# A change to a kernel

A Trainium2 kernel in raw Bass. Each change is traced through the code before it is run; then its result is given, and at the end why.

## The inputs

From the reference program:

~~~python
kernel_name = 'mk_rec_standalone_d1_rec_r8_82b683'
~~~

The reference program's inputs, by name, type and shape:

~~~text
r_x_num: float32 [512, 13]
r_x_cat: int32 [512, 26]
L0_rec_bias: float32 [1]
L0_rec_w_num: float32 [13, 1]
L0_rec_lin_cat: float32 [26, 12500, 1]
L0_rec_v_num: float32 [13, 64]
L0_rec_v_cat: float32 [26, 12500, 64]
L0_rec_W1: float32 [1677, 1024]
L0_rec_b1: float32 [1024]
L0_rec_W2: float32 [1024, 512]
L0_rec_b2: float32 [512]
L0_rec_W3: float32 [512, 256]
L0_rec_b3: float32 [256]
L0_rec_Wo: float32 [256, 1]
L0_rec_bo: float32 [1]
~~~

## The kernel

This version passes the check below. Parts that the changes do not touch are left out, as marked.

~~~python
from contextlib import ExitStack
from functools import partial
import concourse.bass as bass
from concourse import mybir
P = 128
F32 = mybir.dt.float32
F32R = mybir.dt.float32r
BF16 = mybir.dt.bfloat16
I32 = mybir.dt.int32
U8 = mybir.dt.uint8
ALU = mybir.AluOpType
ACT = mybir.ActivationFunctionType
AX = mybir.AxisListType
NUM = 13
FIELDS, VOCAB, K = 26, 12500, 64
ROW = K + 1
ROW_BYTES = 4 * ROW
BATCH = 512
TILES = BATCH // P
LAST = TILES - 1
H1, H2, H3 = 1024, 512, 256
CHUNKS = FIELDS * K // P
GROUPS = (CHUNKS + 1) // 2
HALF = 512
QUARTER = 256
STACK = 32
NV = K + 2
NW0, NV0, NX0 = 0, H1, H1 + NV
NSEL0 = NX0 + BATCH
NCOLS = NSEL0 + P
NROWS = 16
NPARTS = [slice(0, 544), slice(544, NX0), slice(NX0, NCOLS)]
W1_ITEMS, W2_ITEMS, W3_ITEMS = CHUNKS, (H1 // P) * H2 // H1, (H2 // P) * H3 // H1
ITEMS = W1_ITEMS + W2_ITEMS + W3_ITEMS
RING = 4
BIAS_SLOT = 2
SHARED = W1_ITEMS + 1
SLOTS = 3
LATE_CHUNK = CHUNKS - 2
LATE = [(2, 2 * LATE_CHUNK + 1), (2, 2 * LATE_CHUNK), (3, 2 * LATE_CHUNK + 1)]
LATE_TILES = [2, 3]
SP_SHARE = [P, 80, 96]
SP_ROWS = sum(SP_SHARE)
LATE_ROWS = [(i, p) for i, n in enumerate(SP_SHARE) for p in range(n)]
LATE_ROWS += [(i, p) for i, n in enumerate(SP_SHARE) for p in range(n, P)]
SLOW_ROWS = [3, 5]
ACT_HIGH = [(n // CHUNKS, n % CHUNKS) for n in range(CHUNKS + 4)]
ACT_HIGH += [(t, 0) for t in range(2, TILES)] + [(LAST, CHUNKS - 2), (LAST, CHUNKS - 1)]
DVE_HIGH = [(t, c) for t in range(TILES) for c in range(CHUNKS) if (t, c) not in ACT_HIGH]
LATE_FIELDS = [2 * LATE_CHUNK, 2 * LATE_CHUNK + 1]
def chunks_of(j):
    return 2 * j, min(2 * j + 2, CHUNKS)
def deepfm_kernel(nc, x_cat, late_cat, table, late_tables, numeric, row_consts, bias_rows, weights, out):
    with ExitStack() as ctx:
        def sb(name, shape, dt=F32):
            return ctx.enter_context(nc.sbuf_tensor(name, shape, dt))
        def ps(name, shape):
            return ctx.enter_context(nc.psum_tensor(name, shape, F32))
        def sem(name):
            return ctx.enter_context(nc.semaphore(name))
        cat = sb("cat", [P, TILES, FIELDS], I32)
        field_base = sb("field_base", [P, TILES, FIELDS], I32)
        rows = sb("rows", [P, TILES, FIELDS], I32)
        g = sb("g", [P, CHUNKS + len(LATE_TILES), 2 * ROW])
        late_cols = sb("late_cols", [1, len(LATE_ROWS)], I32)
        ident = sb("ident", [P, P])
        ident_r = sb("ident_r", [P, P], F32R)
        w_hi = sb("w_hi", [P, ITEMS, H1], F32R)
        w_lo = sb("w_lo", [P, ITEMS, H1], F32R)
        raw = sb("raw", [P, RING, H1])
        out_rows = raw[0:LAST, 0, 0:P]
        out_last = raw[0:1, 0, P:2 * P]
        biases = raw[:, BIAS_SLOT, 0:H2 + H3]
        biased3 = raw[:, (BIAS_SLOT + 1) % RING, 0:H3]
        num_r = sb("num_r", [P, NCOLS], F32R)
        consts = sb("consts", [P, H3 + 2])
        v_sq = sb("v_sq", [STACK, 1])
        x_hi = sb("x_hi", [P, SLOTS, P], F32R)
        x_lo = sb("x_lo", [P, SLOTS, P], F32R)
        h1t_hi = sb("h1t_hi", [P, H1 // P, P], F32R)
        h1t_lo = sb("h1t_lo", [P, H1 // P, P], F32R)
        h2t_hi = sb("h2t_hi", [P, H2 // P, P], F32R)
        h2t_lo = sb("h2t_lo", [P, H2 // P, P], F32R)
        junk_sq = sb("junk_sq", [P, 2 * P], BF16)
        junk_h3 = sb("junk_h3", [P, H3], BF16)
        junk_fm = junk_h3[:, 0:K]
        field_sum = sb("field_sum", [P, 2, GROUPS, ROW])
        sq_sum = sb("sq_sum", [P, 2, GROUPS])
        num_terms = sb("num_terms", [P, TILES, NV + 2])
        lin_const = sb("lin_const", [P, 1])
        num_sq_half = sb("num_sq_half", [P, TILES])
        s_vec = sb("s_vec", [P, ROW])
        s_all = sb("s_all", [P, ROW])
        fm_a = sb("fm_a", [P, 1])
        fm_b = sb("fm_b", [P, 1])
        fm_c = sb("fm_c", [P, 1])
        fm = sb("fm", [P, TILES])
        deep = sb("deep", [P, TILES])
        totals = sb("totals", [P, LAST])
        hidden = sb("hidden", [P, NCOLS])
        h1 = hidden[:, 0:H1]
        h2 = hidden[:, H1:H1 + H2]
        x_sq = hidden[0:STACK, NX0:NX0 + BATCH]
        sums_flat = field_sum[:, :, :, :].rearrange("p t j v -> p (t j v)")
        late_wrap = sums_flat[0:1, 0:len(LATE_ROWS)]
        wrap = sums_flat[:, GROUPS * ROW:GROUPS * ROW + TILES * FIELDS]
        acc1 = [ps(f"acc1_{i}", [P, HALF]) for i in range(2)]
        xt_ps = [ps(f"xt_ps{i}", [P, HALF]) for i in range(2)]
        ht_ps = [ps(f"ht_ps{i}", [P, HALF]) for i in range(2)]
        acc2 = ps("acc2", [P, HALF])
        acc3 = ps("acc3", [P, HALF])
        twin_ps = [ht_ps[0], ht_ps[1], acc2]
        act_twins = [ht_ps[1], acc2]
        quarter_ps = [ht_ps[0], ht_ps[1], xt_ps[1], acc1[0]]
        cat_in = [sem(f"cat_in{i}") for i in range(2)]
        late_cat_in = sem("late_cat_in")
        late_step = sem("late_step")
        late_ready = sem("late_ready")
        late_in = [sem(f"late_in{i}") for i in range(len(LATE))]
        late_pool_in = sem("late_pool_in")
        num_in = sem("num_in")
        consts_in = sem("consts_in")
        biases_in = sem("biases_in")
        raw_in = [sem(f"raw_in{i}") for i in range(RING)]
        rows_in = [sem(f"rows_in{c}") for c in range(CHUNKS)]
        base_made = sem("base_made")
        zeros_made = sem("zeros_made")
        num_zeroed = sem("num_zeroed")
        ident_made = sem("ident_made")
        ident_r_made = sem("ident_r_made")
        index_step = sem("index_step")
        rows_ready = sem("rows_ready")
        hi_made = sem("hi_made")
        twin_made = sem("twin_made")
        act_twin_made = sem("act_twin_made")
        lo_made = sem("lo_made")
        num_hi_made = sem("num_hi_made")
        num_lo_made = sem("num_lo_made")
        squares_made = sem("squares_made")
        num_ps = sem("num_ps")
        num_step = sem("num_step")
        xt_done = sem("xt_done")
        xhi_act = sem("xhi_act")
        xhi_dve = sem("xhi_dve")
        xlo_done = sem("xlo_done")
        l1_done = sem("l1_done")
        l1_half0 = sem("l1_half0")
        squared = sem("squared")
        summed = sem("summed")
        relu1a = sem("relu1a")
        relu1b = sem("relu1b")
        h1t_done = sem("h1t_done")
        h1hi_done = sem("h1hi_done")
# ... lines 154 to 161 left out
        fm_step = sem("fm_step")
        fm_done = sem("fm_done")
        acc3_free = sem("acc3_free")
        bias3_added = sem("bias3_added")
        deep_done = sem("deep_done")
        totals_made = sem("totals_made")
        row_turned = sem("row_turned")
        result_done = sem("result_done")
        stored = sem("stored")
        block = ctx.enter_context(nc.Block())
        def quarter(q):
            return slice(q * QUARTER, (q + 1) * QUARTER)
        def xt(n):
            return xt_ps[n % 2][:, 0:P]
        def xt_rows(n, count):
            return xt_ps[n % 2][0:count, P:2 * P]
        def is_late(t, c):
            return t in LATE_TILES and c == LATE_CHUNK
        def slot_of(t, c):
            return CHUNKS + LATE_TILES.index(t) if is_late(t, c) else c
        def slots_of(t, j):
            c0, c1 = chunks_of(j)
            return slice(c0, slot_of(t, c1 - 1) + 1, max(1, slot_of(t, c1 - 1) - c0))
        def embeddings(t, j):
            return g[:, slots_of(t, j), 1:1 + 2 * K]
        def linear(t, j):
            return g[:, slots_of(t, j), 0:2 * ROW:2 * ROW - 1]
        def x_high_made(eng, t, c):
            if (t, c) in ACT_HIGH:
                eng.wait_ge(xhi_act, ACT_HIGH.index((t, c)) + 1)
            else:
                eng.wait_ge(xhi_dve, DVE_HIGH.index((t, c)) + 1)
        def chunk_landed(eng, t, c):
            if is_late(t, c):
                for i, (tile, _) in enumerate(LATE):
                    if tile == t:
                        eng.wait_ge(late_in[i], 16 * P)
                if t == LAST:
                    eng.wait_ge(late_pool_in, 16)
            else:
                eng.wait_ge(rows_in[c], 32 * (t + 1))
        def late_numbers(eng, n0, count):
            numbers = [eng.alloc_register(f"late{n}") for n in range(n0, n0 + count)]
            eng.load(numbers, late_cols[0:1, n0:n0 + count])
            return numbers
        def late_row(eng, n, number):
            i, p = LATE_ROWS[n]
            tile, field = LATE[i]
            a = field % 2
            where = bass.ds(eng.snap(number, donate=True), ROW_BYTES)
            to = g[p:p + 1, CHUNKS + LATE_TILES.index(tile), a * ROW:(a + 1) * ROW]
            eng.dma_start(to.bitcast(U8), late_bytes[field][:, where]).then_inc(late_in[i], 16)
            eng.free_register(number)
        late_bytes = {f: late_tables[f].rearrange("v k -> (v k)").bitcast(U8).rearrange("(a b) -> a b", a=1)
                      for f in LATE_FIELDS}
        @block.sync
        def _(sp):
            by_tile = x_cat.rearrange("(t p) f -> p t f", p=P)
            sp.dma_start(cat[:, 0, :], x_cat[0:P, :]).then_inc(cat_in[0], 16)
            sp.dma_start(late_cols[:, :], late_cat).then_inc(late_cat_in, 16)
            sp.dma_start(raw[:, 0, :], weights[0]).then_inc(raw_in[0], 16)
            sp.dma_start(raw[:, 1, :], weights[1]).then_inc(raw_in[1], 16)
            sp.dma_start(raw[:, 2, :], weights[2]).then_inc(raw_in[2], 16)
            sp.dma_start(cat[:, 1:TILES, :], by_tile[:, 1:TILES, :]).then_inc(cat_in[1], 16)
            sp.dma_start(raw[:, 3, :], weights[3]).then_inc(raw_in[3], 16)
            sp.wait_ge(late_ready, 1)
            for n0 in range(0, SP_ROWS, STACK):
                for k, number in enumerate(late_numbers(sp, n0, min(STACK, SP_ROWS - n0))):
                    late_row(sp, n0 + k, number)
            by_rows = out.rearrange("(t b) o -> t (b o)", b=P)
            sp.wait_ge(result_done, 1)
            sp.dma_start(by_rows[0:LAST, :], out_rows).then_inc(stored, 16)
            sp.wait_ge(result_done, 2)
            sp.dma_start(by_rows[LAST:TILES, :], out_last).then_inc(stored, 16)
            sp.wait_ge(stored, 32)
        @block.gpsimd
        def _(pool):
            pool.iota(field_base[:, :, :], [[0, TILES], [VOCAB, FIELDS]], base=0,
                      channel_multiplier=0).then_inc(base_made, 1)
            pool.memset(ident[:, :], 0.0).then_inc(zeros_made, 1)
            pool.wait_ge(zeros_made, 1)
            pool.affine_select(out=ident[:, :], in_=ident[:, :], compare_op=ALU.not_equal, fill=1.0,
                               base=0, pattern=[[-1, P]], channel_multiplier=1).then_inc(ident_made, 1)
            for t in range(TILES):
                if t < 2:
                    pool.wait_ge(rows_ready, t + 1)
                for c in range(CHUNKS):
                    late = is_late(t, c)
                    if t > 0 and not late:
                        pool.wait_ge(xt_done, (t - 1) * CHUNKS + c + 1)
                        if c % 2 == 0:
                            pool.wait_ge(squared, (t - 1) * GROUPS + c // 2 + 1)
                            pool.wait_ge(summed, 2 * ((t - 1) * GROUPS + c // 2 + 1))
                    for a in range(2):
                        if late and (t, 2 * c + a) in LATE:
                            continue
                        pool.indirect_dma_start(
                            g[:, slot_of(t, c), a * ROW:(a + 1) * ROW], None, table,
                            bass.IndirectOffsetOnAxis(rows[:, t, 2 * c + a:2 * c + a + 1], 0))\
                            .then_inc(late_pool_in if late else rows_in[c], 16)
        @block.scalar
        def _(act):
            def weight(i):
                act.wait_ge(lo_made, 2 * (i - RING + 1))
                act.dma_start(raw[:, i % RING, :], weights[i]).then_inc(raw_in[i % RING], 16)
            def numeric_stacks(k0, k1):
                for k in range(k0, k1):
                    n = NSEL0 if k == 1 else NCOLS
                    act.dma_start(hidden[k * STACK:k * STACK + NROWS, 0:n], numeric[:, 0:n])\
                      .then_inc(num_in, 16)
            def high_part(i):
                act.wait_ge(raw_in[i % RING], 16 * (i // RING + 1))
                act.activation(w_hi[:, i, :], raw[:, i % RING, :], ACT.Copy).then_inc(hi_made, 1)
                if i >= SHARED:
                    act.wait_ge(lo_made, 2 * i - 2)
                    act.activation(act_twins[i % 2][:, :].bitcast(F32R), raw[:, i % RING, HALF:H1], ACT.Copy)\
                       .then_inc(act_twin_made, 1)
            def x_high(t, c):
                n = t * CHUNKS + c
                if n >= SLOTS:
                    act.wait_ge(l1_done, n - SLOTS + 1)
                act.wait_ge(xt_done, n + 1)
                act.activation(x_hi[:, n % SLOTS, :], xt(n), ACT.Copy).then_inc(xhi_act, 1)
            def squares(t, j):
                c0, c1 = chunks_of(j)
                for c in range(c0, c1):
                    chunk_landed(act, t, c)
                if j == 0 and t >= 2:
                    act.wait_ge(fm_done, t - 1)
                if t * GROUPS + j > 0:
                    act.wait_ge(squared, t * GROUPS + j)
                act.activation(junk_sq[:, 0:(c1 - c0) * P], embeddings(t, j), ACT.Square,
                               accum_out=sq_sum[:, t % 2, j:j + 1]).then_inc(squared, 1)
            def numeric_high(part):
                act.wait_ge(num_in, 48)
                act.activation(num_r[:, NPARTS[part]], hidden[:, NPARTS[part]], ACT.Copy)\
                   .then_inc(num_hi_made, 1)
            def numeric_squares():
                act.activation(junk_h3[0:STACK, 0:K], hidden[0:STACK, NV0:NV0 + K], ACT.Square,
                               accum_out=v_sq[:, :]).then_inc(squares_made, 1)
                act.wait_ge(num_hi_made, len(NPARTS))
                act.activation(x_sq, x_sq, ACT.Square).then_inc(squares_made, 1)
            def hidden1_relu(t):
                act.wait_ge(l1_half0, t + 1)
                act.activation(h1[:, 0:HALF], acc1[0][:, :], ACT.Relu).then_inc(relu1a, 1)
            def hidden1_high(t, a):
                act.wait_ge(h1t_done, 2 * t + a + 1)
                act.activation(h1t_hi[:, 4 * a:4 * a + 4, :], ht_ps[a][:, :], ACT.Copy)\
                   .then_inc(h1hi_done, 1)
            def hidden2_high(t):
                act.wait_ge(h2t_done, t + 1)
                act.activation(h2t_hi[:, :, :], ht_ps[0][:, :], ACT.Relu).then_inc(h2hi_done, 1)
            act.wait_ge(ident_made, 1)
            act.activation(ident_r[:, :], ident[:, :], ACT.Copy).then_inc(ident_r_made, 1)
            high_part(0)
            high_part(1)
            for c in range(CHUNKS):
                x_high(0, c)
                weight(c + RING)
                if c + 2 <= W1_ITEMS + 1:
                    high_part(c + 2)
                if c == 4:
                    act.wait_ge(num_zeroed, 1)
                    numeric_stacks(0, 1)
                if c == 5:
                    numeric_stacks(1, 3)
                if c == 6:
                    act.dma_start(consts[:, :], row_consts).then_inc(consts_in, 16)
                if c % 2 or c == CHUNKS - 1:
                    squares(0, c // 2)
                if 7 <= c <= 9:
                    numeric_high(c - 7)
                if c == 10:
                    numeric_squares()
            def numbers_by_act(n0, count):
                return iter(enumerate(late_numbers(act, n0, count), n0))
            def rows_by_act(numbers, count):
                for _ in range(count):
                    n, number = next(numbers)
                    late_row(act, n, number)
            hidden1_relu(0)
            x_high(1, 0)
            weight(17)
            high_part(15)
            x_high(1, 1)
            squares(1, 0)
            high_part(16)
            x_high(1, 2)
            high_part(17)
            x_high(1, 3)
            act.wait_ge(lo_made, 2 * (ITEMS - RING + BIAS_SLOT - ITEMS % RING + 1))
            act.dma_start(biases, bias_rows).then_inc(biases_in, 16)
            squares(1, 1)
            hidden1_high(0, 0)
            hidden1_high(0, 1)
            numbers = numbers_by_act(SP_ROWS, 24)
            squares(1, 2)
            rows_by_act(numbers, 4)
            squares(1, 3)
            hidden2_high(0)
            rows_by_act(numbers, 6)
            squares(1, 4)
            rows_by_act(numbers, 7)
            squares(1, 5)
            rows_by_act(numbers, 7)
            squares(1, 6)
            hidden1_relu(1)
            x_high(2, 0)
            hidden1_high(1, 0)
            hidden1_high(1, 1)
            numbers = numbers_by_act(SP_ROWS + 24, 24)
            squares(2, 0)
            rows_by_act(numbers, 4)
            hidden2_high(1)
            rows_by_act(numbers, 8)
            squares(2, 1)
            rows_by_act(numbers, 8)
            squares(2, 2)
            rows_by_act(numbers, 4)
            squares(2, 3)
            numbers = numbers_by_act(SP_ROWS + 48, 32)
            rows_by_act(numbers, 4)
            squares(2, 4)
            rows_by_act(numbers, 5)
            squares(2, 5)
            rows_by_act(numbers, 5)
            squares(2, 6)
            hidden1_relu(2)
            x_high(3, 0)
            hidden1_high(2, 0)
            hidden1_high(2, 1)
            rows_by_act(numbers, 3)
            squares(3, 0)
            hidden2_high(2)
            rows_by_act(numbers, 5)
            squares(3, 1)
            rows_by_act(numbers, 5)
            squares(3, 2)
            rows_by_act(numbers, 5)
            squares(3, 3)
            squares(3, 4)
            x_high(3, 11)
            squares(3, 5)
            x_high(3, 12)
            squares(3, 6)
            act.wait_ge(l1_half0, TILES)
            for q in range(2):
                act.activation(h1[:, quarter(q)], acc1[0][:, quarter(q)], ACT.Relu).then_inc(relu1a, 1)
            for q in range(4):
                act.wait_ge(h1t_done, 2 * LAST + q + 1)
                act.activation(h1t_hi[:, 2 * q:2 * q + 2, :], quarter_ps[q][:, 0:QUARTER], ACT.Copy)\
                   .then_inc(h1hi_done, 1)
            act.wait_ge(l2_done, TILES)
            act.activation(hidden[:, H1:H1 + QUARTER], acc2[:, 0:QUARTER], ACT.Relu).then_inc(relu2, 1)
            for a in range(2):
                act.wait_ge(h2t_done, TILES + a)
                act.activation(h2t_hi[:, 2 * a:2 * a + 2, :], ht_ps[a][:, 0:2 * P], ACT.Copy)\
                   .then_inc(h2hi_done, 1)
        @block.vector
        def _(dve):
            flat = cat[:, :, :].rearrange("p t f -> p (t f)")
            all_rows = rows[:, :, :].rearrange("p t f -> p (t f)")
            base = field_base[:, :, :].rearrange("p t f -> p (t f)")
            def row_numbers(cols, step):
                dve.tensor_scalar(wrap[:, cols], flat[:, cols], 0.0, float(VOCAB), ALU.is_lt, ALU.mult)\
                   .then_inc(index_step, 1)
                dve.wait_ge(index_step, step + 1)
                dve.scalar_tensor_tensor(wrap[:, cols], flat[:, cols], -float(VOCAB), wrap[:, cols],
                                         ALU.max, ALU.add).then_inc(index_step, 1)
                dve.wait_ge(index_step, step + 2)
                dve.wait_ge(base_made, 1)
                dve.scalar_tensor_tensor(all_rows[:, cols], wrap[:, cols], float(VOCAB - 1), base[:, cols],
                                         ALU.min, ALU.add).then_inc(rows_ready, 1)
            def late_row_numbers():
                dve.wait_ge(late_cat_in, 16)
                dve.tensor_scalar(late_wrap, late_cols[:, :], 0.0, float(VOCAB), ALU.is_lt, ALU.mult)\
                   .then_inc(late_step, 1)
                dve.wait_ge(late_step, 1)
                dve.scalar_tensor_tensor(late_wrap, late_cols[:, :], -float(VOCAB), late_wrap,
                                         ALU.max, ALU.add).then_inc(late_step, 1)
                dve.wait_ge(late_step, 2)
                dve.tensor_scalar(late_cols[:, :], late_wrap, float(VOCAB - 1), float(ROW_BYTES),
                                  ALU.min, ALU.mult).then_inc(late_ready, 1)
            def low_part(d):
                i, cols = d // 2, slice(d % 2 * HALF, (d % 2 + 1) * HALF)
# ... lines 447 to 449 left out
                elif d % 2 == 0:
                    dve.wait_ge(twin_made, 2 * SHARED + i - SHARED + 1)
                    twin = ht_ps[0]
                else:
                    dve.wait_ge(act_twin_made, i - SHARED + 1)
                    twin = act_twins[i % 2]
                dve.tensor_tensor(w_lo[:, i, cols], raw[:, i % RING, cols], twin[:, :],
                                  ALU.subtract).then_inc(lo_made, 1)
            def numeric_low(part, rows_, cols):
                dve.wait_ge(num_hi_made, part + 1)
                tile = num_r[rows_, cols]
                dve.tensor_tensor(tile, hidden[rows_, cols], tile.bitcast(F32), ALU.subtract)\
                   .then_inc(num_lo_made, 1)
            def numeric_terms():
                dve.wait_ge(num_ps, TILES)
                terms = acc3[:, 0:TILES * (NV + 2)].rearrange("p (t v) -> p t v", t=TILES)
                dve.tensor_copy(num_terms[:, :, 0:NV + 1], terms[:, :, 0:NV + 1])\
                   .then_inc(acc3_free, 1)
                dve.wait_ge(consts_in, 16)
                dve.tensor_tensor(lin_const[:, :], consts[:, H3:H3 + 1], consts[:, H3 + 1:H3 + 2],
                                  ALU.add).then_inc(num_step, 1)
                dve.wait_ge(acc3_free, 1)
                dve.wait_ge(num_step, 1)
                dve.tensor_scalar(num_sq_half[:, :], num_terms[:, :, NV], -0.5, lin_const[:, :],
                                  ALU.mult, ALU.add).then_inc(num_step, 1)
                dve.wait_ge(num_step, 2)
                dve.tensor_tensor(num_terms[:, :, K], num_terms[:, :, K], num_sq_half[:, :],
                                  ALU.add).then_inc(num_step, 1)
            def x_low(t, c):
                n = t * CHUNKS + c
                if (t, c) in DVE_HIGH:
                    dve.wait_ge(l1_done, n - SLOTS + 1)
                    dve.wait_ge(xt_done, n + 1)
                    dve.tensor_copy(x_hi[:, n % SLOTS, :], xt(n)).then_inc(xhi_dve, 1)
                x_high_made(dve, t, c)
                dve.tensor_tensor(x_lo[:, n % SLOTS, :], xt(n), x_hi[:, n % SLOTS, :].bitcast(F32),
                                  ALU.subtract).then_inc(xlo_done, 1)
            def sums(t, j):
                for c in range(*chunks_of(j)):
                    chunk_landed(dve, t, c)
                dve.tensor_reduce(field_sum[:, t % 2, j, 0:K],
                                  embeddings(t, j).rearrange("p c (a k) -> p k c a", a=2),
                                  AX.XY, ALU.add).then_inc(summed, 1)
                dve.tensor_reduce(field_sum[:, t % 2, j, K:ROW], linear(t, j), AX.XY, ALU.add)\
                   .then_inc(summed, 1)
            def hidden1_relu(t):
                dve.wait_ge(l1_done, (t + 1) * CHUNKS)
                dve.tensor_scalar(h1[:, HALF:H1], acc1[1][:, :], 0.0, None, ALU.max).then_inc(relu1b, 1)
            def hidden1_low(t, a):
                dve.wait_ge(h1hi_done, 2 * t + a + 1)
                dve.tensor_tensor(h1t_lo[:, 4 * a:4 * a + 4, :],
                                  ht_ps[a][:, :].rearrange("p (c b) -> p c b", b=P),
                                  h1t_hi[:, 4 * a:4 * a + 4, :].bitcast(F32), ALU.subtract)\
                   .then_inc(h1lo_done, 1)
            def hidden2_bias(t):
                dve.wait_ge(l2_done, t + 1)
                dve.wait_ge(biases_in, 16)
                dve.tensor_tensor(h2, acc2[:, :], biases[:, 0:H2], ALU.add).then_inc(relu2, 1)
            def hidden2_low(t):
                dve.wait_ge(h2hi_done, t + 1)
                dve.scalar_tensor_tensor(h2t_lo[:, :, :], ht_ps[0][:, :].rearrange("p (c b) -> p c b", b=P),
                                         0.0, h2t_hi[:, :, :].bitcast(F32), ALU.max, ALU.subtract)\
                   .then_inc(h2lo_done, 1)
            def field_sums(t):
                dve.wait_ge(summed, 2 * (t + 1) * GROUPS)
                dve.tensor_reduce(s_vec[:, :], field_sum[:, t % 2, :, :].rearrange("p j k -> p k j"), AX.X,
                                  ALU.add).then_inc(fm_step, 1)
            def all_sums(t):
                dve.wait_ge(fm_step, 5 * t + 1)
                dve.tensor_tensor(s_all[:, :], s_vec[:, :], num_terms[:, t, 0:ROW], ALU.add)\
                   .then_inc(fm_step, 1)
                dve.wait_ge(squared, (t + 1) * GROUPS)
                dve.tensor_reduce(fm_b[:, :], sq_sum[:, t % 2, :], AX.X, ALU.add).then_inc(fm_step, 1)
            def interactions(t):
                dve.wait_ge(fm_step, 5 * t + 3)
                dve.tensor_tensor_reduce(junk_fm, s_all[:, 0:K], s_all[:, 0:K], 0.5, 0.0,
                                         ALU.mult, ALU.add, fm_a[:, :]).then_inc(fm_step, 1)
                dve.scalar_tensor_tensor(fm_c[:, :], fm_b[:, :], -0.5, s_all[:, K:ROW],
                                         ALU.mult, ALU.add).then_inc(fm_step, 1)
                dve.wait_ge(fm_step, 5 * t + 5)
                dve.tensor_tensor(fm[:, t:t + 1], fm_c[:, :], fm_a[:, :], ALU.add).then_inc(fm_done, 1)
            def deep_sum(t):
                dve.wait_ge(l3_done, t + 1)
                h3 = acc3[:, 0:H3]
                if t < LAST:
                    dve.tensor_tensor(biased3, h3, biases[:, H2:H2 + H3], ALU.add).then_inc(bias3_added, 1)
                    dve.wait_ge(bias3_added, t + 1)
                    h3 = biased3
                dve.scalar_tensor_tensor(junk_h3[:, :], h3, 0.0, consts[:, 0:H3],
                                         ALU.max, ALU.mult, accum_out=deep[:, t:t + 1])\
                   .then_inc(deep_done, 1)
            def first_totals():
                dve.wait_ge(fm_done, LAST)
                dve.wait_ge(deep_done, LAST)
                dve.tensor_tensor(totals[:, :], fm[:, 0:LAST], deep[:, 0:LAST], ALU.add)\
                   .then_inc(totals_made, 1)
            def first_rows(n):
                dve.wait_ge(row_turned, 1)
                dve.tensor_copy(out_rows, xt_rows(n, LAST)).then_inc(result_done, 1)
            def last_row(n):
                dve.wait_ge(row_turned, 2)
                dve.tensor_copy(out_last, xt_rows(n, 1)).then_inc(result_done, 1)
            dve.wait_ge(cat_in[0], 16)
            row_numbers(slice(0, FIELDS), 0)
            late_row_numbers()
            dve.memset(hidden[:, :], 0.0).then_inc(num_zeroed, 1)
            low_part(0)
            low_part(1)
            for c in range(CHUNKS):
                x_low(0, c)
                if c == 2:
                    dve.wait_ge(cat_in[1], 16)
                    row_numbers(slice(FIELDS, TILES * FIELDS), 2)
                low_part(2 * c + 2)
                low_part(2 * c + 3)
# ... lines 565 to 665 left out
        def _(pe):
            halves = [(acc1[a], slice(a * HALF, (a + 1) * HALF)) for a in range(2)]
            pick = num_r[:, NSEL0:NCOLS]
            def twin(i):
                pe.wait_ge(hi_made, i + 1)
                if i >= SHARED:
                    pe.wait_ge(lo_made, 2 * i if i == SHARED else 2 * i - 1)
                    pe.matmul(ht_ps[0][:, :], ident_r[:, :], w_hi[:, i, 0:HALF], start=True, stop=True)\
                        .then_inc(twin_made, 1)
                    return
                for a in range(2):
                    d = 2 * i + a
# ... lines 678 to 681 left out
            def turn_rows(t, c):
                n = t * CHUNKS + c
                if n >= 2:
                    pe.wait_ge(xlo_done, n - 1)
                chunk_landed(pe, t, c)
                pe.transpose(xt(n), g[:, slot_of(t, c), 1:1 + P], ident[:, :]).then_inc(xt_done, 1)
            def first_step(t, turn=None):
                n = t * CHUNKS
                x_high_made(pe, t, 0)
                for a, relu in enumerate((relu1a, relu1b)):
                    acc, w = halves[a]
                    pe.wait_ge(relu, t)
# ... lines 694 to 703 left out
            def layer1_a(t, c):
                n = t * CHUNKS + c
                x_high_made(pe, t, c)
                for acc, w in halves:
                    pe.matmul(acc[:, :], x_hi[:, n % SLOTS, :], w_hi[:, c, w], start=(c == 0), stop=False)
            def layer1_b(t, c):
                n = t * CHUNKS + c
                if t == 0:
                    pe.wait_ge(lo_made, 2 * (c + 1))
                for acc, w in halves:
                    pe.matmul(acc[:, :], x_hi[:, n % SLOTS, :], w_lo[:, c, w], start=False, stop=False)
                pe.wait_ge(xlo_done, n + 1)
                for acc, w in halves:
                    mm = pe.matmul(acc[:, :], x_lo[:, n % SLOTS, :], w_hi[:, c, w], start=False, stop=False)
                mm.then_inc(l1_done, 1)
            def layer1_last(t):
# ... lines 720 to 723 left out
                x_high_made(pe, t, c)
                for a, (acc, w) in enumerate(halves):
                    pe.matmul(acc[:, :], x_hi[:, n % SLOTS, :], w_hi[:, c, w], start=False, stop=False)
                    pe.matmul(acc[:, :], x_hi[:, n % SLOTS, :], w_lo[:, c, w], start=False, stop=False)
                    if a == 0:
                        pe.wait_ge(xlo_done, n + 1)
                    pe.matmul(acc[:, :], x_lo[:, n % SLOTS, :], w_hi[:, c, w], start=False, stop=True)\
                        .then_inc(l1_half0 if a == 0 else l1_done, 1)
            def layer1_numeric(t):
                for acc, w in halves:
                    pe.matmul(acc[:, :], num_r[:, NX0 + t * P:NX0 + (t + 1) * P], num_r[:, w],
                              start=False, stop=False)
            def step(t, c):
                layer1_a(t, c)
                turn_rows(t, c + 1)
                layer1_b(t, c)
            def numeric_terms(t):
                at = t * (NV + 2)
                pe.matmul(acc3[:, at:at + NV], num_r[:, NX0 + t * P:NX0 + (t + 1) * P],
                          num_r[:, NV0:NV0 + NV], start=True, stop=True)
                pe.matmul(acc3[:, at + NV:at + NV + 1], x_sq[:, t * P:(t + 1) * P], v_sq[:, :],
                          start=True, stop=True).then_inc(num_ps, 1)
            def turn_hidden1(t, a):
                pe.wait_ge((relu1a, relu1b)[a], t + 1)
                if t == 0:
                    pe.wait_ge(lo_made, 2 * ITEMS)
                elif a == 0:
                    pe.wait_ge(h2lo_done, t)
                else:
                    pe.wait_ge(h1lo_done, 2 * t)
                for c in range(4):
                    mm = pe.transpose(ht_ps[a][:, c * P:(c + 1) * P],
                                      h1[:, a * HALF + c * P:a * HALF + (c + 1) * P], ident[:, :])
                mm.then_inc(h1t_done, 1)
            def layer2(t, half):
                chunks = [(c, W1_ITEMS + c // 2, slice(c % 2 * H2, (c % 2 + 1) * H2))
                          for c in range(4 * half, 4 * half + 4)]
                if half == 0 and t > 0:
                    pe.wait_ge(relu2, t)
                pe.wait_ge(h1hi_done, 2 * t + half + 1)
# ... lines 764 to 772 left out
            def turn_hidden2(t):
                pe.wait_ge(relu2, t + 1)
                pe.wait_ge(h1lo_done, 2 * t + 1)
                for c in range(4):
                    mm = pe.transpose(ht_ps[0][:, c * P:(c + 1) * P], h2[:, c * P:(c + 1) * P],
                                      ident[:, :])
                mm.then_inc(h2t_done, 1)
            i3 = W1_ITEMS + W2_ITEMS
            def layer3_high(chunks, first=False):
                for c in chunks:
                    w = slice(c * H3, (c + 1) * H3)
                    pe.matmul(acc3[:, 0:H3], h2t_hi[:, c, :], w_hi[:, i3, w], start=(first and c == 0),
                              stop=False)
                    pe.matmul(acc3[:, 0:H3], h2t_hi[:, c, :], w_lo[:, i3, w], start=False, stop=False)
            def layer3_low(chunks, last):
                for c in chunks:
                    mm = pe.matmul(acc3[:, 0:H3], h2t_lo[:, c, :], w_hi[:, i3, c * H3:(c + 1) * H3],
                                   start=False, stop=(last and c == H2 // P - 1))
                return mm
            def layer3(t):
                if t == 0:
                    pe.wait_ge(acc3_free, 1)
                else:
                    pe.wait_ge(deep_done, t)
                pe.wait_ge(h2hi_done, t + 1)
                layer3_high(range(4), True)
                pe.wait_ge(h2lo_done, t + 1)
                layer3_low(range(4), True).then_inc(l3_done, 1)
            def first_rows(n):
                pe.wait_ge(totals_made, 1)
                pe.matmul(xt_rows(n, LAST), totals[:, :], ident[:, :], start=True, stop=True)\
                    .then_inc(row_turned, 1)
            def last_row(n):
                pe.wait_ge(fm_done, TILES)
                pe.matmul(xt_rows(n, 1), fm[:, LAST:TILES], ident[:, :], start=True, stop=False)
                pe.wait_ge(deep_done, TILES)
                pe.matmul(xt_rows(n, 1), deep[:, LAST:TILES], ident[:, :], start=False, stop=True)\
                    .then_inc(row_turned, 1)
# ... lines 811 to 813 left out
            for c in range(CHUNKS - 1):
                twin(c + 1)
                if c + 1 in SLOW_ROWS:
                    layer1_a(0, c)
                    layer1_b(0, c)
                    turn_rows(0, c + 1)
                else:
                    step(0, c)
                if c == CHUNKS - 2:
# ... lines 823 to 856 left out
            for t in range(2, TILES):
# ... lines 858 to 871 left out
                if t == LAST:
# ... lines 873 to 877 left out
                    pe.wait_ge(result_done, 1)
                else:
                    step(t, 7)
                for c in range(8, CHUNKS - 1):
# ... lines 882 to 891 left out
            def part2(c, at):
                i, w0 = W1_ITEMS + c // 2, c % 2 * H2 + at
                return i, slice(w0, w0 + QUARTER)
            def part2_high(chunks, acc, at):
                for c in chunks:
                    i, w = part2(c, at)
                    pe.matmul(acc, h1t_hi[:, c, :], w_hi[:, i, w], start=False, stop=False)
                    pe.matmul(acc, h1t_hi[:, c, :], w_lo[:, i, w], start=False, stop=False)
            def part2_low(chunks, acc, at):
                for c in chunks:
                    i, w = part2(c, at)
                    mm = pe.matmul(acc, h1t_lo[:, c, :], w_hi[:, i, w], start=False,
                                   stop=(c == H1 // P - 1))
                return mm
            def turn_quarter(q):
                for c in range(2):
                    mm = pe.transpose(quarter_ps[q][:, c * P:(c + 1) * P],
                                      h1[:, (2 * q + c) * P:(2 * q + c + 1) * P], ident[:, :])
                mm.then_inc(h1t_done, 1)
# ... lines 911 to 953 left out
def kernel(r_x_num, r_x_cat, L0_rec_bias, L0_rec_w_num, L0_rec_lin_cat, L0_rec_v_num, L0_rec_v_cat,
# ... lines 955 to 961 left out
    v_cat, lin_cat = np.asarray(L0_rec_v_cat), np.asarray(L0_rec_lin_cat)
    table = np.empty((FIELDS, VOCAB, ROW), f32)
    table[0::2, :, 1:], table[0::2, :, :1] = v_cat[0::2], lin_cat[0::2]
    table[1::2, :, :K], table[1::2, :, K:] = v_cat[1::2], lin_cat[1::2]
    table = table.reshape(FIELDS * VOCAB, ROW)
    numeric = np.zeros((NROWS, NCOLS), f32)
    numeric[:NUM, :H1] = W1[:NUM]
# ... lines 969 to 982 left out
    weights = np.concatenate([
        W1[NUM:].reshape(W1_ITEMS, P, H1),
        W2.reshape(W2_ITEMS, 2, P, H2).transpose(0, 2, 1, 3).reshape(W2_ITEMS, P, H1),
        W3.reshape(W3_ITEMS, 4, P, H3).transpose(0, 2, 1, 3).reshape(W3_ITEMS, P, H1)])
    late_at = np.array([(LATE[i][0] * P + p, LATE[i][1]) for i, p in LATE_ROWS])
    late_cat = np.ascontiguousarray(x_cat[late_at[:, 0], late_at[:, 1]]).reshape(1, len(LATE_ROWS))
    by_field = table.reshape(FIELDS, VOCAB, ROW)
    arrays = {"x_cat": x_cat, "late_cat": late_cat, "table": table, "numeric": numeric, "row_consts": row_consts,
              "bias_rows": bias_rows, "weights": weights, **{f"late_table{f}": by_field[f] for f in LATE_FIELDS}}
    nc = bacc.Bacc("TRN2", target_bir_lowering=False, num_devices=1)
    args = {name: nc.dram_tensor(f"in_{name}", a.shape, mybir.dt.from_np(a.dtype), kind="ExternalInput").ap()
            for name, a in arrays.items()}
    out = nc.dram_tensor("out", (BATCH, 1), F32, kind="ExternalOutput").ap()
# ... lines 996 to 998 left out
    r = run_bass_kernel_spmd(nc, [{f"in_{name}": a for name, a in arrays.items()}], core_ids=[0])
    return r.results[0]["out"]
~~~

## The check

Each version is built for the chip and then run in the instruction-level simulator with its race detector on. The run must end, and the outputs must be finite and agree with the reference within bounds. A version can fail by a data race, a semaphore race, a deadlock, NaN or inf, wrong values, a read of memory that it has not written, or a refusal by the build. The simulator fills memory that was never written with NaN and refuses most reads of bytes that still belong to an earlier tile. The race detector takes semaphore waits and drains, with what follows from them, as order. Queue order serves between TensorE's matmuls and transposes, except in the row-tile case below; on another engine it does not order a compute instruction's write after an earlier compute instruction's read, whatever the distance. It also counts as data races, when nothing orders them, two engines on one PSUM bank and 32-partition quadrant, reads included; two matmuls from different row tiles of one tiling mode into one bank and quadrant; and two Pool instructions in which different Q7 cores both read or both write the same 16 partitions, the cores being counted from each operand's start partition. A wait on an engine's compute instruction covers its earlier compute instructions. Most reads of SBUF or PSUM bytes last written under another tensor's name are refused, padding included.

## Change 1, to the kernel above

~~~diff
--- before.py
+++ after.py
@@ -37,9 +37,9 @@
 SHARED = W1_ITEMS + 1
 SLOTS = 3
 LATE_CHUNK = CHUNKS - 2
-LATE = [(2, 2 * LATE_CHUNK + 1), (2, 2 * LATE_CHUNK), (3, 2 * LATE_CHUNK + 1)]
+LATE = [(2, 2 * LATE_CHUNK + 1), (2, 2 * LATE_CHUNK), (3, 2 * LATE_CHUNK + 1), (3, 2 * LATE_CHUNK)]
 LATE_TILES = [2, 3]
-SP_SHARE = [P, 80, 96]
+SP_SHARE = [P, 100, 86, 0]
 SP_ROWS = sum(SP_SHARE)
 LATE_ROWS = [(i, p) for i, n in enumerate(SP_SHARE) for p in range(n)]
 LATE_ROWS += [(i, p) for i, n in enumerate(SP_SHARE) for p in range(n, P)]
@@ -47,6 +47,8 @@
 ACT_HIGH = [(n // CHUNKS, n % CHUNKS) for n in range(CHUNKS + 4)]
 ACT_HIGH += [(t, 0) for t in range(2, TILES)] + [(LAST, CHUNKS - 2), (LAST, CHUNKS - 1)]
 DVE_HIGH = [(t, c) for t in range(TILES) for c in range(CHUNKS) if (t, c) not in ACT_HIGH]
+FIRST_ROWS = [2, 1, 4, 1, 4, 2, 2, 2, 1, 1, 1, 1, 2]
+ACT_ROWS = len(LATE) * P - SP_ROWS
 LATE_FIELDS = [2 * LATE_CHUNK, 2 * LATE_CHUNK + 1]
 def chunks_of(j):
     return 2 * j, min(2 * j + 2, CHUNKS)
@@ -60,7 +62,7 @@
             return ctx.enter_context(nc.semaphore(name))
         cat = sb("cat", [P, TILES, FIELDS], I32)
         field_base = sb("field_base", [P, TILES, FIELDS], I32)
-        rows = sb("rows", [P, TILES, FIELDS], I32)
+        rows = field_base
         g = sb("g", [P, CHUNKS + len(LATE_TILES), 2 * ROW])
         late_cols = sb("late_cols", [1, len(LATE_ROWS)], I32)
         ident = sb("ident", [P, P])
@@ -103,7 +105,7 @@
         x_sq = hidden[0:STACK, NX0:NX0 + BATCH]
         sums_flat = field_sum[:, :, :, :].rearrange("p t j v -> p (t j v)")
         late_wrap = sums_flat[0:1, 0:len(LATE_ROWS)]
-        wrap = sums_flat[:, GROUPS * ROW:GROUPS * ROW + TILES * FIELDS]
+        wrap = sums_flat[:, 2 * GROUPS * ROW - TILES * FIELDS:2 * GROUPS * ROW]
         acc1 = [ps(f"acc1_{i}", [P, HALF]) for i in range(2)]
         xt_ps = [ps(f"xt_ps{i}", [P, HALF]) for i in range(2)]
         ht_ps = [ps(f"ht_ps{i}", [P, HALF]) for i in range(2)]
@@ -117,7 +119,6 @@
         late_step = sem("late_step")
         late_ready = sem("late_ready")
         late_in = [sem(f"late_in{i}") for i in range(len(LATE))]
-        late_pool_in = sem("late_pool_in")
         num_in = sem("num_in")
         consts_in = sem("consts_in")
         biases_in = sem("biases_in")
@@ -196,8 +197,6 @@
                 for i, (tile, _) in enumerate(LATE):
                     if tile == t:
                         eng.wait_ge(late_in[i], 16 * P)
-                if t == LAST:
-                    eng.wait_ge(late_pool_in, 16)
             else:
                 eng.wait_ge(rows_in[c], 32 * (t + 1))
         def late_numbers(eng, n0, count):
@@ -246,19 +245,18 @@
                 if t < 2:
                     pool.wait_ge(rows_ready, t + 1)
                 for c in range(CHUNKS):
-                    late = is_late(t, c)
-                    if t > 0 and not late:
+                    if is_late(t, c):
+                        continue
+                    if t > 0:
                         pool.wait_ge(xt_done, (t - 1) * CHUNKS + c + 1)
                         if c % 2 == 0:
                             pool.wait_ge(squared, (t - 1) * GROUPS + c // 2 + 1)
                             pool.wait_ge(summed, 2 * ((t - 1) * GROUPS + c // 2 + 1))
                     for a in range(2):
-                        if late and (t, 2 * c + a) in LATE:
-                            continue
                         pool.indirect_dma_start(
                             g[:, slot_of(t, c), a * ROW:(a + 1) * ROW], None, table,
                             bass.IndirectOffsetOnAxis(rows[:, t, 2 * c + a:2 * c + a + 1], 0))\
-                            .then_inc(late_pool_in if late else rows_in[c], 16)
+                            .then_inc(rows_in[c], 16)
         @block.scalar
         def _(act):
             def weight(i):
@@ -311,15 +309,24 @@
             def hidden2_high(t):
                 act.wait_ge(h2t_done, t + 1)
                 act.activation(h2t_hi[:, :, :], ht_ps[0][:, :], ACT.Relu).then_inc(h2hi_done, 1)
+            def numbers_by_act(n0, count):
+                return iter(enumerate(late_numbers(act, SP_ROWS + n0, count), SP_ROWS + n0))
+            def rows_by_act(numbers, count):
+                for _ in range(count):
+                    n, number = next(numbers)
+                    late_row(act, n, number)
             act.wait_ge(ident_made, 1)
             act.activation(ident_r[:, :], ident[:, :], ACT.Copy).then_inc(ident_r_made, 1)
             high_part(0)
             high_part(1)
+            act.wait_ge(late_ready, 1)
+            first = numbers_by_act(0, 32)
             for c in range(CHUNKS):
                 x_high(0, c)
                 weight(c + RING)
                 if c + 2 <= W1_ITEMS + 1:
                     high_part(c + 2)
+                rows_by_act(first, FIRST_ROWS[c])
                 if c == 4:
                     act.wait_ge(num_zeroed, 1)
                     numeric_stacks(0, 1)
@@ -333,12 +340,6 @@
                     numeric_high(c - 7)
                 if c == 10:
                     numeric_squares()
-            def numbers_by_act(n0, count):
-                return iter(enumerate(late_numbers(act, n0, count), n0))
-            def rows_by_act(numbers, count):
-                for _ in range(count):
-                    n, number = next(numbers)
-                    late_row(act, n, number)
             hidden1_relu(0)
             x_high(1, 0)
             weight(17)
@@ -351,59 +352,40 @@
             x_high(1, 3)
             act.wait_ge(lo_made, 2 * (ITEMS - RING + BIAS_SLOT - ITEMS % RING + 1))
             act.dma_start(biases, bias_rows).then_inc(biases_in, 16)
-            squares(1, 1)
+            rows_by_act(first, 8)
             hidden1_high(0, 0)
             hidden1_high(0, 1)
-            numbers = numbers_by_act(SP_ROWS, 24)
-            squares(1, 2)
-            rows_by_act(numbers, 4)
-            squares(1, 3)
+            numbers = numbers_by_act(32, 32)
+            rows_by_act(numbers, 24)
             hidden2_high(0)
-            rows_by_act(numbers, 6)
-            squares(1, 4)
-            rows_by_act(numbers, 7)
-            squares(1, 5)
-            rows_by_act(numbers, 7)
-            squares(1, 6)
+            rows_by_act(numbers, 8)
+            numbers = numbers_by_act(64, 32)
+            rows_by_act(numbers, 14)
             hidden1_relu(1)
             x_high(2, 0)
             hidden1_high(1, 0)
+            rows_by_act(numbers, 1)
             hidden1_high(1, 1)
-            numbers = numbers_by_act(SP_ROWS + 24, 24)
-            squares(2, 0)
+            rows_by_act(numbers, 17)
+            numbers = numbers_by_act(96, 32)
+            rows_by_act(numbers, 1)
+            hidden2_high(1)
+            rows_by_act(numbers, 31)
+            numbers = numbers_by_act(128, 32)
             rows_by_act(numbers, 4)
-            hidden2_high(1)
-            rows_by_act(numbers, 8)
-            squares(2, 1)
-            rows_by_act(numbers, 8)
-            squares(2, 2)
-            rows_by_act(numbers, 4)
-            squares(2, 3)
-            numbers = numbers_by_act(SP_ROWS + 48, 32)
-            rows_by_act(numbers, 4)
-            squares(2, 4)
-            rows_by_act(numbers, 5)
-            squares(2, 5)
-            rows_by_act(numbers, 5)
-            squares(2, 6)
             hidden1_relu(2)
             x_high(3, 0)
             hidden1_high(2, 0)
+            rows_by_act(numbers, 1)
             hidden1_high(2, 1)
-            rows_by_act(numbers, 3)
-            squares(3, 0)
+            rows_by_act(numbers, 27)
             hidden2_high(2)
-            rows_by_act(numbers, 5)
-            squares(3, 1)
-            rows_by_act(numbers, 5)
-            squares(3, 2)
-            rows_by_act(numbers, 5)
-            squares(3, 3)
-            squares(3, 4)
+            numbers = numbers_by_act(160, 19)
+            rows_by_act(numbers, 19)
+            numbers = numbers_by_act(179, ACT_ROWS - 179)
+            rows_by_act(numbers, ACT_ROWS - 179)
             x_high(3, 11)
-            squares(3, 5)
             x_high(3, 12)
-            squares(3, 6)
             act.wait_ge(l1_half0, TILES)
             for q in range(2):
                 act.activation(h1[:, quarter(q)], acc1[0][:, quarter(q)], ACT.Relu).then_inc(relu1a, 1)
@@ -492,6 +474,14 @@
                                   AX.XY, ALU.add).then_inc(summed, 1)
                 dve.tensor_reduce(field_sum[:, t % 2, j, K:ROW], linear(t, j), AX.XY, ALU.add)\
                    .then_inc(summed, 1)
+                if t * GROUPS + j > GROUPS:
+                    if j == 0:
+                        dve.wait_ge(fm_done, t - 1)
+                    dve.wait_ge(squared, t * GROUPS + j)
+                    rows_ = embeddings(t, j)
+                    dve.scalar_tensor_tensor(junk_sq[:, 0:rows_.shape[1] * P].rearrange("p (c k) -> p c k", k=P),
+                                             rows_, 1.0, rows_, ALU.mult, ALU.mult,
+                                             accum_out=sq_sum[:, t % 2, j:j + 1]).then_inc(squared, 1)
             def hidden1_relu(t):
                 dve.wait_ge(l1_done, (t + 1) * CHUNKS)
                 dve.tensor_scalar(h1[:, HALF:H1], acc1[1][:, :], 0.0, None, ALU.max).then_inc(relu1b, 1)
~~~

### Trace

1. The diff, hunk by hunk.
   - `LATE` gains (3, 22). `SP_SHARE` = [128, 100, 86, 0].
   - `FIRST_ROWS` and `ACT_ROWS` are new.
   - `rows = field_base` replaces a tensor of its own.
   - `wrap` moves to the tail of `field_sum`.
   - `late_pool_in` and its waits go. Pool skips late chunks altogether.
   - ACT takes `late_ready` before tile 0, issues 32 late rows early and 166 more later, and keeps `squares` for tile 0 and (1,0) only.
   - DVE `sums` gains a `scalar_tensor_tensor` into `junk_sq` and `sq_sum`, incrementing `squared`.

2. Row counts. SP_ROWS = 314, so `LATE_ROWS` has 512 entries and ACT_ROWS = 198. SP steps 0, 32, ..., 288, the last trip taking 26. ACT's share is 28 rows of i=1 (p 100..127), 42 of i=2 (p 86..127) and 128 of i=3. `FIRST_ROWS` sums to 2+1+4+1+4+2+2+2+1+1+1+1+2 = 24, plus the later 8 = 32. The others are 24+8, 14+1+17, 1+31, 4+1+27, 19, and 198-179 = 19. The total is 32·5+19+19 = 198. Every iterator is used up before the next is allocated, so at most 32 late registers are live on ACT. That is the peak the old ACT code and SP also reach.

3. Late semaphores. Each `late_in[i]` gets 128·16 = 2048, the value in `eng.wait_ge(late_in[i], 16 * P)`. Tile 3 waits on i=2 and i=3. Row i=3 goes to `g[p, 14, 0:65]` with a = 22 % 2 = 0, from `late_bytes[22]`, and 22 is in `LATE_FIELDS`. So both halves of slot 14 are filled, and the Pool gather that used to fill the first half is replaced. The wait takes the full total, which suits increments coming from two queues.

4. `wrap` and `late_wrap`. `field_sum` has 2·7·65 = 910 columns. `late_wrap` is now 0:512 and `wrap` is 806:910. At the old start of 455 they would have met; now they are disjoint. The second `row_numbers` uses 832:910, which lies in the buffer of odd tiles and is first overwritten by late groups of tile 1. Is the `late_wrap` read ordered before `sums(0, 0)`? ACT's `weight(4)` waits `lo_made` 2, incremented by DVE behind `late_row_numbers`, and DVE's `x_low(0, 1)` waits for the ACT copy after that. So order exists once x_low(0,1) is passed. The placement of `sums(0, 0)` is in left-out lines, but the change leaves that placement alone.

5. `rows` aliasing `field_base`. `scalar_tensor_tensor(all_rows[:, cols], wrap[:, cols], ..., base[:, cols], ...)` is now in place with an identical pattern for input and output, each element read before it is written. Could a later use need the old base? The first call covers columns 0:26, the second 26:104, and nothing reads base again. Iota is ordered by `base_made`. Pool reads tile 0 after `rows_ready` 1 (bytes 0:104) while DVE writes bytes 104:416, which are disjoint. Tiles 1 to 3 follow `rows_ready` 2.

6. Space. `late_cols` grows 512 bytes and `rows` gives back 416, net +96. Bytes per partition:
   - cat and field_base 832, g 7800, late_cols 2048, idents 1024;
   - w_hi and w_lo 147456, raw 16384, num_r 6920, consts and v_sq 1036;
   - x 3072, h1t 8192, h2t 4096, junk 1024, field_sum 3640, sq_sum 56, num_terms 1088;
   - lin_const and num_sq_half 20, s_vec and s_all 520, fm_a to fm_c 12, fm, deep and totals 44, hidden 6920.

   The sum is 212184, and about 212544 if each is padded to 32 bytes. The Trainium skill, "SBUF — State Buffer", leaves 224 minus 16 KiB, about 208 KiB. It fits, by about 300 bytes.

7. ACT start. `act.wait_ge(late_ready, 1)` sits after `high_part(1)`. Could DVE need ACT before `late_ready`? `row_numbers` needs `cat_in[0]` and `base_made`; `late_row_numbers` needs `late_cat_in` from an SP DMA issued before any wait. None needs ACT. The wait also orders the register loads after the DVE write of `late_cols`.

8. `squared`. ACT makes 7 increments for tile 0 and the eighth for (1,0). DVE's condition `t * GROUPS + j > GROUPS` starts at (1,1) with value 8, so no group is doubled or missed; the total is 28. DVE (1,1) waits `squared` 8, which only ACT can reach. (1,2) waits 9, its own predecessor, and (3,6) waits 27. Each increment follows a wait for the previous value, so no wait can be met by two different sets. ACT reaches squares(1,0) behind `x_high(1, 1)` and `weight(17)` (lo_made 28, made in DVE's tile-0 loop, c=12), neither needing work behind DVE's (1,1) in the usual order.

9. Buffers of the new instruction. `junk_sq` was last written by ACT at (1,0), ordered by the wait for 8; later writes are ordered by the `squared` waits. `sq_sum[:, t % 2, j]` is reused at t=2: `fm_done` 1 follows `interactions(0)`, hence `all_sums(0)`. At t=3 `fm_done` 2 does likewise. `all_sums(t)` still waits `squared` 7(t+1), and `field_sums(t)` before it already needs `sums(t, 6)` issued.

10. Does the `fm_done` wait on DVE itself hang? It needs `interactions(0)` issued before `sums(2, 0)` and `interactions(1)` before `sums(3, 0)`. That order is in left-out lines 565 to 665. Formerly only ACT held this wait, so the passing code does not prove it. Nothing printed puts an interaction behind the sums two tiles later; this stays the open risk.

11. Shapes. `embeddings(1, 1)` is [128, 2, 128]; (2,5) slices 10:14:3, two slots 10 and 13; (3,5) slices 10:15:4, slots 10 and 14; (t,6) is one slot. The output view has `rows_.shape[1] * P` columns, 256 or 128, inside `junk_sq`. Both SBUF inputs start at partition 0. The bf16 output with an fp32 accumulator is the form `deep_sum` uses. The value is (x·1.0)·x summed, equal to Square's sum.

12. Pool reuse of g. Tile t's gather for c still waits `xt_done`, and at even c both `squared` and `summed` for the group, so the DVE square is covered. Skipping c=11 at tiles 2 and 3 drops no later wait, since c=12 has its own. `rows_in[11]` is waited on only for tiles 0 and 1.

13. Removed ACT waits. With squares gone from ACT, its writes keep their own: `l1_done` for `x_hi`, `h1t_done` for `h1t_hi`, `h2t_done` for `h2t_hi`, `l1_half0` for h1. Late rows write only slots 13 and 14, which nobody read before. Deadlock by rows: tile 2's ACT rows are all in the first 28. Tile 3's last rows follow `hidden2_high(2)`, as 15 rows needed for (3,11) did before, so PE already provides `h2t_done` 3 ahead of that chunk.

14. Weighing. Counts, aliases, space and semaphore chains close. The riskiest new access is DVE's write of `sq_sum` at t ≥ 2, closed by `dve.wait_ge(fm_done, t - 1)`, whose place relative to `interactions` is unseen. The forecast is that the version passes.

Verdict before the run: it passes the check (chance of passing: 82 in 100).

### Result

The version passed the check. It also gave the right result on a Trainium2 chip.

## Why change 1 passed

A near version failed with a data race:

~~~text
RaceCondition: Single-core race (core 0)
WRITE(field_sum) without proper synchronization with prior op READ(field_sum) which is DVE instruction #3, but this WRITE is only synchronized with DVE instructions through #2.
Prior Instruction I-1215 : DVE TensorScalarPtr wait:S[base_made]>=1 out=[dt.int32@field_base_set:[[104, 128], [1, 26]]] in=[dt.float32@field_sum_set+455:[[910, 128], [1, 26]], 12499, dt.int32@field_base_set:[[104, 128], [1, 26]]] op0=AluOpType.min reverse0=False op1=AluOpType.add reverse1=False apply_transpose=False is_tensor_scalar_addr=False is_scalar_tensor_tensor=True is_tensor_tensor_scan=False negate_second_output=False  update:S[rows_ready]++1
[cut]
~~~

From that version to this one:

~~~diff
--- before.py
+++ after.py
@@ -106,5 +106,5 @@
         sums_flat = field_sum[:, :, :, :].rearrange("p t j v -> p (t j v)")
         late_wrap = sums_flat[0:1, 0:len(LATE_ROWS)]
-        wrap = sums_flat[:, GROUPS * ROW:GROUPS * ROW + TILES * FIELDS]
+        wrap = sums_flat[:, 2 * GROUPS * ROW - TILES * FIELDS:2 * GROUPS * ROW]
         acc1 = [ps(f"acc1_{i}", [P, HALF]) for i in range(2)]
         xt_ps = [ps(f"xt_ps{i}", [P, HALF]) for i in range(2)]
~~~

`LATE` grows from three to four entries, so `late_wrap = sums_flat[0:1, 0:len(LATE_ROWS)]` grows from 384 to 512 columns. The deciding line is `wrap = sums_flat[:, 2 * GROUPS * ROW - TILES * FIELDS:2 * GROUPS * ROW]`, columns 806:910. It keeps the two scratch areas of `field_sum` apart.

The near version had `wrap` at 455:559, which meets 0:512 on partition 0 in columns 455:512. Its message prints the prior read: I-1215, 26 columns from `field_sum_set+455`, DVE instruction #3, the last operation of the first `row_numbers`. The unsynchronised write is not printed. It is likely the first `tensor_scalar` of `late_row_numbers`, which waits only for `late_cat_in`. DVE's last wait on itself there was `index_step` 2, matching "only synchronized with DVE instructions through #2". The rule, from the check's text and the message, is that queue order on DVE does not order a write after an earlier read.

The kernel before the change was safe because 384 is below 455. In this version the first `row_numbers` uses 806:832 and the second 832:910, both clear of 512. Those columns belong to the odd-tile buffer, in groups 5 and 6, first written by `sums` for tile 1.

The trace in hindsight. The forecast was right. Step 4 decided it: "At the old start of 455 they would have met; now they are disjoint", which the near version's race confirms. Recounts agree: 314 SP rows and 198 ACT rows, `squared` reaching 28, 212184 bytes before padding and 212544 with it. Step 10 rested on left-out lines for the place of `interactions` relative to the sums two tiles later; the pass settles that the `fm_done` wait does not hang. Part of step 8 ("in the usual order") and the placement of `sums(0, 0)` in step 4 rested on unseen lines too; the run found no deadlock or race there. The build also settles that the space fits.

To carry over. When a longer list enlarges a scratch view carved from a shared SBUF tensor, recompute the column ranges of every view of that tensor. Where two meet, look for a semaphore wait between the earlier read and the later write, even when both are on DVE.
